# A change to a kernel

A Trainium2 kernel in raw Bass. Each change is traced through the code before it is run; then its result is given, and at the end why.

## The inputs

From the reference program:

~~~python
kernel_name = 'mk_adj_preln_d4_adj_r2_2b6bec'
~~~

The reference program's inputs, by name, type and shape:

~~~text
x: float32 [8192, 128]
adj: int32 [8192, 8192]
L0_gnn_W: float32 [128, 128]
L0_gnn_a: float32 [256, 1]
L1_gnn_W: float32 [128, 128]
L1_gnn_a: float32 [256, 1]
L2_gnn_W: float32 [128, 128]
L2_gnn_a: float32 [256, 1]
L3_gnn_W: float32 [128, 128]
L3_gnn_a: float32 [256, 1]
~~~

## The kernel

This version passes the check below. Parts that the changes do not touch are left out, as marked.

~~~python
from contextlib import ExitStack
import numpy as np
import concourse.bass as bass
from concourse import mybir
P = 128
F = 128
N = 8192
BLOCKS = 4
W = P * BLOCKS
GROUPS = N // W
LAST = GROUPS - 1
KT = N // P
CHUNKS = 4
JC = KT // CHUNKS
WORDS = W // 16
# ... lines 16 to 19 left out
PT = 8
PIECES = KT // PT * BLOCKS
QP = PIECES // CHUNKS
ADJ_RING = 4
BIN_RING = 8
# ... lines 25 to 30 stand in the diff
ALPHA = 0.2
EPS = 1e-5
THR = 1e-4
LIFT = 2.0 ** 64
STEEP = 4.0
# ... lines 36 to 40 left out
ONE_SWEEP = (1, 2)
EARLY = KT - 2 * BLOCKS
# ... lines 43 to 45 left out
F16 = mybir.dt.float16
U16 = mybir.dt.uint16
U8 = mybir.dt.uint8
I32 = mybir.dt.int32
ALU = mybir.AluOpType
# ... lines 51 to 56 stand in the diff
        self.tiles = slice(0, EARLY) if early else slice(0, KT)
        self.rows = slice(0, BLOCKS) if early else slice(0, KT)
        self.maximum = n + 1 if layer < 3 else n + 3
WHOLE = {0: Start(0, 0), 3: Start(5, 3)}
SOON = {1: Start(1, 1, True), 2: Start(3, 2, True)}
LATE = {1: Start(2, 1), 2: Start(4, 2)}
class Rows:
    def __init__(self, layer, value, unit=False, into=None):
        self.layer, self.value, self.unit = layer, value, unit
        self.blocks = 1 if unit else BLOCKS
        self.parity = 0 if unit else value % 2
        self.half = value if unit else value // 2
        self.tiles = bass.ds(value, 1) if unit else slice(value * BLOCKS, (value + 1) * BLOCKS)
        self.into = bass.ds(into, 1) if unit and into is not None else self.tiles
        self.to = REPROJECT if unit else layer + 1
        self.swept = None if unit else layer * GROUPS + value
        self.two = not unit and value == 0 and layer in ONE_SWEEP
        self.final = not unit and value == LAST and layer == LAYERS - 1
        self.by_dma = not unit and layer < 3 and value < LAST
# ... lines 76 to 81 stand in the diff
    def at(self, base):
        self.base, self.n = base, 0
    def did(self, ins):
        self.n += 1
        ins.then_inc(self.sem, 1)
# ... lines 87 to 91 left out
def need(eng, sem, n):
    if n > 0:
        eng.wait_ge(sem, n)
def every_group(layer, body, tail):
    groups = [Rows(layer, v) for v in range(GROUPS)]
    before = Rows(layer - 1, LAST) if layer in ONE_SWEEP else None
    for v, g in enumerate(groups):
        body(g, groups[v - 1] if v else before)
    if layer + 1 not in ONE_SWEEP:
        tail(groups[-1])
def values_made(layer, tile, again=False):
    base = {0: 0, 1: KT, 2: 2 * KT + EARLY, 3: 3 * KT + 2 * EARLY}[layer]
    return (base + (KT if again else 0) + tile) // SUB + 1
def ahead(v, c):
    return (v, c + LEAD) if c + LEAD < CHUNKS else (v + 1, c + LEAD - CHUNKS)
def build(nc, x, adj, ws, avs, out):
# ... lines 108 to 118 left out
    adj_pieces = adj.rearrange("(g h p o) (k c) -> g k h o p c", h=2, p=P, o=2, c=PT * P)
    degree_rows = nc.dram_tensor("degree_rows", (N,), F32).ap()
    with ExitStack() as ctx:
# ... lines 122 to 125 left out
        def sem(name):
            return ctx.enter_context(nc.semaphore(name))
        bits = sb("bits", [P, GROUPS, KT, WORDS], U16)
        vals = sb("vals", [P, KT, F + 2], F32)
        wh1 = sb("wh1", [P, KT + 1, F + 2], F32)
        mask = sb("mask", [P, 2, JC, W], U8)
        adj_int = sb("adj_int", [P, ADJ_RING, PT * P], I32)
        adj_pairs = sb("adj_pairs", [P, BIN_RING // 2, PT * P], F16)
# ... lines 134 to 147 left out
        packer = sb("packer", [P, BLOCKS, WORDS], F16)
# ... lines 149 to 157 left out
        R = sb("R", [P, KT], F32)
# ... lines 159 to 164 left out
        degree_parts = sb("degree_parts", [P, KT, KT // PT], F32)
# ... lines 166 to 180 left out
        nm = sb("nm", [P, BLOCKS], F32)
        acc = [ps(f"acc{k}", [P, 2, 512]) for k in range(2)]
        ps_bc = ps("ps_bc", [P, 512])
        ps_wh = ps("ps_wh", [P, 2, 512])
        ps_pack = ps("ps_pack", [P, 512])
# ... lines 186 to 191 stand in the diff
        wh = wh1[:, 0:KT, 0:F]
        wh_and_spare = wh1[:, :, 0:F]
        ps_tr = ps_wh[:, 0, :]
        ps_s = ps_wh[:, 1, :]
        ps_mean = ps_wh[:, 1, 2 * P:2 * P + F]
        projected = ps_wh[:, :, 0:2 * (F + 2)].rearrange("p a (b f) -> p a b f", b=2)
        mask_words = flat(mask).bitcast(U16).rearrange("p (a b k w) -> p a b k w", a=2, b=JC, k=PLANES)
        adj_bytes = flat(adj_pairs).bitcast(U8).rearrange("p (r c o) -> p r c o", c=PT * P, o=2)
        after_layer_0 = flat(adj_pairs).bitcast(F32)
# ... lines 201 to 208 left out
        late_sums = [ps_pack[:, b * (F + 2):(b + 1) * (F + 2)] for b in range(3)] + [ps_bc[:, 0:F + 2]]
        ps_row_late = ps_tr
        h_halves = flat(h).bitcast(U16).rearrange("p (b f o) -> p b f o", b=BLOCKS, o=2)
        hT_halves = flat(hT).bitcast(U16).rearrange("p (b f o) -> p b f o", b=BLOCKS, o=2)
        halves, turned = flat(hT).bitcast(U16), flat(h).bitcast(U16)
        summed_up = h
        vals_of_trip = after_layer_0[:, 1024:1024 + TRIP * (F + 1)].rearrange("p (t f) -> p t f", t=TRIP)
        validb_of_trip = flat(adj_pairs).bitcast(BF16)[:, 2 * 1600:2 * 1600 + TRIP]
        mask_of_unit = flat(adj_int).bitcast(BF16)[:, 0:TRIP * P].rearrange("p (t i) -> p t i", i=P)
        q_of_unit = flat(q)[:, 0:TRIP * P].rearrange("p (n i) -> p n i", i=P)
        kept_of_unit = flat(q).bitcast(U8)[:, 8 * TRIP * P:9 * TRIP * P].rearrange("p (t i) -> p t i", i=P)
        nothing = packer[:, :, :].rearrange("p b w -> p (b w)")
# ... lines 221 to 233 left out
        wT_done = sem("wT_done")
        wT_copied = sem("wT_copied")
        wa_done = sem("wa_done")
        wa_copied = sem("wa_copied")
        adj_in = [sem(f"adj_in{k}") for k in range(ADJ_RING)]
# ... lines 239 to 244 stand in the diff
        smax_ready = sem("smax_ready")
        S_ready = sem("S_ready")
        numbered = sem("numbered")
        h_mean_ready = sem("h_mean_ready")
        mean_done = sem("mean_done")
# ... lines 250 to 282 left out
        x_in_0 = [sem(f"x_in_0_{c}") for c in range(CHUNKS)]
# ... lines 284 to 330 left out
        block = ctx.enter_context(nc.Block())
        @block.sync
        def _(sp):
            def load_x(c):
                t = slice(c * JC, (c + 1) * JC)
# ... lines 336 to 351 stand in the diff
                sp.dma_start(xin[:, :, :], by_group(sources[k])[v]).then_inc(x_in[k][v % 2], 16)
            def store(g):
                sp.wait_ge(x_new[g.layer], g.value + 1)
                sp.dma_start(by_group(targets[g.layer])[g.value], xnew[:, :, :]).then_inc(x_out[g.layer][g.parity], 16)
            def load_next_rows(g):
                sp.wait_ge(x_out[g.layer][g.parity], g.half * 16 + 16)
                load_rows(g.layer, g.value + 1)
            def turn_halves(g):
                n = g.layer * LAST + g.value + 1
                sp.wait_ge(halves_ready, 2 * n)
                sp.dma_start_transpose(turned.rearrange("p (n r) -> p n r", r=P), halves[:, :]).then_inc(turned_in, 16)
            def store_r(k):
                sp.wait_ge(rT_copied, k + 1)
                sp.dma_start(rows[k], r_rows).then_inc(rows_out, 16)
                sp.wait_ge(rows_out, 16 * (k + 1))
# ... lines 367 to 387 stand in the diff
            def turn_degrees():
                sp.wait_ge(degree_ready, 1)
                sp.dma_start(degree_rows.rearrange("(h p o) -> p h o", p=P, o=2),
                             degree[:, :].rearrange("p (h o) -> p h o", o=2)).then_inc(degree_out, 16)
                sp.wait_ge(degree_out, 16)
                sp.dma_start(degree[:, :], degree_rows.rearrange("(t p) -> p t", p=P), allow_slow_non_contiguous=True)\
                    .then_inc(degree_in, 16)
            def transfers(g, before):
                if g.layer == 1 and g.value == 4:
                    turn_degrees()
                if g.two:
                    store(before)
                    all_stored(before.layer)
# ... lines 401 to 403 left out
                if g.value < LAST:
                    load_row(g.layer, g.value + 1)
                if g.layer == 2 and g.value == 0:
                    sp.wait_ge(wh_ready[2], GROUPS)
                    sp.dma_start(whole(wh2), wh).then_inc(redo_stored, 16)
                if g.value > 0:
                    store(before)
                    load_next_rows(before)
                    if before.by_dma:
                        turn_halves(before)
            def store_halves(g):
                for a in range(2):
                    m = slice(2 * a, 2 * a + 2)
                    sp.wait_ge(half_new, a + 1)
                    sp.dma_start(by_group(targets[g.layer])[g.value][:, m, :], xnew[:, m, :]).then_inc(half_out, 16)
            for k in range(LAYERS):
# ... lines 420 to 423 left out
                if last:
                    sp.wait_ge(x_out[k][0], 16 * (GROUPS // 2))
                    sp.wait_ge(x_out[k][1], 16 * (GROUPS // 2 - 1))
                    sp.wait_ge(half_out, 2 * 16)
                elif k + 1 not in ONE_SWEEP:
                    all_stored(k)
                if k == 2:
                    sp.wait_ge(redo_known, 1)
                    units = sp.value_load(redo_counts[0:1, 0:1], min_val=1, max_val=KT)
                    spare = sp.value_load(redo_counts[0:1, 2:3], min_val=0, max_val=KT)
                    with sp.Fori(0, units) as u:
                        sp.wait_ge(redo_stored, u * 16 + 16)
                        sp.dma_start(xin[:, 0, :], by_tile(xs)[u]).then_inc(unit_x_in, 16)
                        sp.dma_start(wh_rows[:, :], by_tile(wh2)[u]).then_inc(unit_wh_in, 16)
                        sp.wait_ge(unit_x_new, u + 1)
                        sp.dma_start(by_tile(x3)[(u + spare) % (KT + 1)], xnew[:, 0, :]).then_inc(redo_stored, 16)
                    sp.wait_ge(redo_stored, units * 16 + 16)
        @block.gpsimd
        def _(pool):
# ... lines 443 to 446 left out
            nc.gpsimd.memset(packer[:, :, :], 0.0).then_inc(consts_ready, 1)
# ... lines 448 to 452 left out
            for h in range(2):
                for m in range(4):
                    nc.gpsimd.affine_select(out=packer[:, h, :], in_=packer[:, h, :], compare_op=ALU.not_equal,
                                            fill=float(2 ** (4 * h + m)), base=-WORDS * m,
                                            pattern=[[-1, WORDS]], channel_multiplier=1).then_inc(consts_ready, 1)
# ... lines 458 to 466 left out
            for n, to in enumerate([scales(st)[0][:, :] for st in starts] + [found[:, 0:1], found[:, 1:2], S[:, :]]):
                pool.wait_ge(smax_ready, n + 1)
                nc.gpsimd.partition_all_reduce(to, smax[:, :], P, RMAX).then_inc(S_ready, 1)
                if n == LATE[1].n:
                    for t in range(KT):
                        nc.gpsimd.memset(number[:, t:t + 1], float(t + 1)).then_inc(numbered, 1)
                    pool.wait_ge(adj_packed, GROUPS * PIECES)
                    nc.gpsimd.memset(packer[:, :, :], 0.0).then_inc(nothing_ready, 1)
        @block.vector
        def _(dve):
# ... lines 477 to 481 left out
            def variance(st, g, n):
# ... lines 483 to 492 left out
                else:
                    nc.vector.tensor_scalar(ve[:, m], ve[:, m], 1.0 / F, EPS, ALU.mult, ALU.add)\
                        .then_inc(var_ready[g.to], 1)
            def normal_scales(st, g, n):
                m = slice(0, g.blocks)
                if n == 0:
                    dve.wait_ge(sd_ready[g.to], g.value + 1)
# ... lines 500 to 510 left out
                else:
                    nc.vector.scalar_tensor_tensor(nm[:, m], mean2[:, m], -0.5, rs[:, m], ALU.mult, ALU.mult)\
                        .then_inc(norm_ready[g.to], 1)
# ... lines 514 to 587 left out
            def start_of_layer(st):
                if st.layer == 0:
                    unpack(Rows(st.layer, 0), 0)
# ... lines 591 to 593 left out
                if st.layer == 3:
                    unpack(Rows(st.layer, 0), 0)
# ... lines 596 to 614 left out
            def planes(words, buf):
                for b in range(PLANES):
                    op, amount = (ALU.logical_shift_left, 6 - b) if b <= 6 else (ALU.logical_shift_right, 1)
                    last = nc.vector.tensor_scalar(mask_words[:, buf, :, b, :], words, amount, ONES, op,
                                                   ALU.bitwise_and)
# ... lines 620 to 626 stand in the diff
                for j in range(JC):
                    t = c * JC + j
                    row, R_ = rrow[:, g.parity, :], R
                    if g.two:
                        st = SOON[g.layer] if t < EARLY else LATE[g.layer]
                        row, R_ = (row, R_early) if t < EARLY else (rrow_late, R)
# ... lines 633 to 641 left out
                    need(dve, q_used, g.swept * KT + t + 1 - RING)
                    nc.vector.scalar_tensor_tensor(q[:, j % RING, :], row, column(R_, t), mask[:, c % 2, j, :],
# ... lines 644 to 647 left out
            def both_parts(to, g, c):
                steps(nc.vector.tensor_tensor(by_halves(to), acc[g.parity][:, :, c:2 * (F + 2):F + 2],
                                              by_halves(factor[:, :]), ALU.mult))
                steps.did(nc.vector.tensor_tensor(to[:, 0:3], to[:, 0:3], ps_pack[:, c:3 * (F + 2):F + 2], ALU.add))
                steps.did(nc.vector.tensor_tensor(to[:, 3:4], to[:, 3:4], ps_bc[:, c:c + 1], ALU.add))
# ... lines 653 to 709 left out
            def new_rows(g, n):
                if n == 0:
                    dve.wait_ge(x_in[g.layer][g.parity], g.half * 16 + 16)
# ... lines 713 to 717 left out
                elif n == 0:
                    dve.wait_ge(elu_neg, g.swept - GROUPS + 1)
                    steps.did(nc.vector.scalar_tensor_tensor(o[:, :, :], o[:, :, :], 0.0, xin[:, :, :],
                                                             ALU.max, ALU.add))
                else:
                    dve.wait_ge(elu_exp, g.swept - GROUPS + 1)
# ... lines 724 to 875 left out
            def sweep(g, before):
                if g.value > 0:
                    loads = GROUPS // 2 - 1 + g.parity
                    dve.wait_ge(row_in[g.parity], (g.half + (g.parity + loads * g.layer)) * 16)
# ... lines 880 to 898 left out
            def last_halves(g):
# ... lines 900 to 919 left out
                dve.wait_ge(x_in[g.layer][g.parity], g.half * 16 + 16)
# ... lines 921 to 936 left out
            for k in range(LAYERS):
# ... lines 938 to 940 left out
                if k == 2:
# ... lines 942 to 944 left out
                    with dve.Fori(0, units) as value:
                        u = Rows(2, value, unit=True)
# ... lines 947 to 955 left out
        def _(pe):
# ... lines 957 to 960 left out
            last.then_inc(wT_done, 1)
            pe.wait_ge(wT_copied, 1)
            for k in range(LAYERS):
                last = nc.tensor.matmul(ps_s[:, 2 * k:2 * k + 2], wT[:, k, :], a_sb[:, k, :], start=True, stop=True)
# ... lines 965 to 981 stand in the diff
                if i == JC // BLOCKS - 1:
                    pe.wait_ge(norm_by_pool, c + 1)
                else:
                    pe.wait_ge(norm_ready[0], c * (JC // BLOCKS - 1) + i + 1)
                need(pe, hT_ready[0], v - 1)
# ... lines 987 to 990 left out
            def first_project(v):
                pe.wait_ge(hT_ready[0], v + 1)
                need(pe, wh_ready[0], v - 1)
# ... lines 994 to 998 left out
            for v in range(GROUPS):
                if v + 1 < GROUPS:
                    first_transposes(v + 1)
                first_project(v)
                if v == QP:
                    pack(0, 0)
# ... lines 1005 to 1008 left out
            def spread(columns, to):
                for b in range(columns.shape[1]):
                    last = nc.tensor.matmul(to[:, b * P:(b + 1) * P], columns[:, b:b + 1].broadcast_to([P, P]),
                                            ident[:, :], start=True, stop=True)
                return last
            def turn_r(k, to):
                nc.tensor.transpose(to[0:KT, 0:P], r[:, :], ident[:, :]).then_inc(rT_done, 1)
# ... lines 1016 to 1021 left out
            def last_tiles(g):
                for a in range(2):
                    for t in range(KT - RING, KT):
                        if a == 0:
                            pe.wait_ge(q_ready, g.swept * KT + (t + 1))
                        for b in (2 * a, 2 * a + 1):
                            to, _ = sums(g, t, b)
                            last = nc.tensor.matmul(to, q[:, t % RING, b * P:(b + 1) * P], vals[:, t, 0:width(g.layer)],
                                                    start=False, stop=(t == KT - 1), skip_group_check=True)
                    last.then_inc(half_summed, 1)
            def chunk(g, c, between):
                for j in range(JC):
                    t = c * JC + j
# ... lines 1035 to 1042 left out
                    pe.wait_ge(q_ready, g.swept * KT + (t + 1))
                    for b in range(BLOCKS):
                        to, first = sums(g, t, b)
                        last = nc.tensor.matmul(to, q[:, j % RING, b * P:(b + 1) * P], vals[:, t, 0:width(g.layer)],
                                                start=first, stop=(t == KT - 1 or g.two and t == EARLY - 1), skip_group_check=True)
# ... lines 1048 to 1055 stand in the diff
                for b in range(g.blocks):
                    last = nc.tensor.transpose(ps_tr[:, b * P:(b + 1) * P], h[:, b, :], ident[:, :])
                last.then_inc(tr_done[g.to], 1)
            def project(g):
                pe.wait_ge(hT_ready[g.to], g.value + 1)
# ... lines 1061 to 1063 left out
                last.then_inc(wh_done[g.to], 1)
            def sweep(g, before):
                need(pe, acc_free, g.swept - 1)
                def between(t):
                    if before and before.layer < 3:
                        if t == (36 if g.two else 52) and not before.by_dma:
                            transposes(before)
                        if t == (39 if g.two else 57):
                            project(before)
                    if g.value == 0 and not g.two and t == 7:
                        pe.wait_ge(row_ready, WHOLE[g.layer].n + 1)
                        turn_r(g.layer, ps_bc)
                    if g.last and t == 23:
                        pe.wait_ge(r_ready, SOON[g.layer + 1].n + 1)
                        spread(r_early[:, :], ps_bc).then_inc(row_done, 1)
# ... lines 1079 to 1086 left out
                for c in range(CHUNKS):
# ... lines 1088 to 1092 left out
            def trip_of_unit(u, i):
                p = u.value * TRIPS + i
                pe.wait_ge(unit_mask_ready, p + 1)
                for t in range(TRIP):
                    nc.tensor.matmul(counts_of_unit, mask_of_unit[:, t, :], validb_of_trip[:, t:t + 1],
                                     start=False, stop=False, skip_group_check=True)
                for t in range(TRIP):
                    pe.wait_ge(unit_q_ready, p * TRIP + (t + 1))
                    last = nc.tensor.matmul(acc[0][:, 0, 0:F + 1], q_of_unit[:, t, :], vals_of_trip[:, t, :],
                                            start=False, stop=False, skip_group_check=True)
                last.then_inc(unit_q_used, 1)
            for k in range(LAYERS):
                if k in WHOLE:
                    mean_row(k)
                    pe.wait_ge(r_ready, WHOLE[k].n + 1)
                    spread(r[:, 0:BLOCKS], ps_bc).then_inc(row_done, 1)
                every_group(k, sweep, last_tail)
                if k == 2:
                    pe.wait_ge(acc_free, 3 * GROUPS)
# ... lines 1112 to 1115 left out
                    with pe.Fori(0, units) as value:
                        u = Rows(2, value, unit=True)
                        nc.tensor.matmul(acc[0][:, 0, 0:P], nothing, nothing, start=True, stop=False,
                                         skip_group_check=True)
                        pe.wait_ge(unit_columns, value + 1)
                        spread(columns_2[:, :], ps_bc).then_inc(unit_row_done, 1)
                        with pe.Fori(0, trips) as i:
                            trip_of_unit(u, i)
                        nc.tensor.matmul(acc[0][:, 0, 0:P], nothing, nothing, start=False, stop=True,
                                         skip_group_check=True).then_inc(unit_swept, 1)
                        transposes(u)
                        project(u)
# ... lines 1128 to 1142 stand in the diff
            def first_deviations(c):
                t = slice(c * JC, (c + 1) * JC)
                act.wait_ge(var_ready[0], c + 1)
                nc.scalar.activation(sd_0[:, t], ve_0[:, t], ACT.Sqrt).then_inc(sd_ready[0], 1)
            def first_hT(v):
                act.wait_ge(tr_done[0], v + 1)
                need(act, wh_done[0], v - 1)
                nc.scalar.activation(hT_0[v % 2][:, :, :], turned_0[v % 2][:, :].rearrange("p (b f) -> p b f", b=BLOCKS),
                                     ACT.Relu, accum_out=h_sum[:, v:v + 1]).then_inc(hT_ready[0], 1)
            def first_wh(v):
                act.wait_ge(wh_done[0], v + 1)
                t = slice(v * BLOCKS, (v + 1) * BLOCKS)
                nc.scalar.activation(wh[:, t, :].rearrange("p (a b) f -> p a b f", a=2),
                                     projected_0[v % 2][:, :, :, 0:F], ACT.Copy)
                nc.scalar.activation(s[:, :, t].rearrange("p c (a b) -> p a b c", a=2),
                                     projected_0[v % 2][:, :, :, F:F + 2], ACT.Copy).then_inc(wh_ready[0], 1)
# ... lines 1159 to 1164 left out
            nc.scalar.activation(wT[:, :, :], ps_tr[:, :].rearrange("p (k f) -> p k f", k=LAYERS), ACT.Copy)\
                .then_inc(wT_copied, 1)
            act.wait_ge(wa_done, 1)
            nc.scalar.activation(w_sb[:, :, F:F + 2], ps_s[:, 0:8].rearrange("p (k c) -> p k c", k=LAYERS), ACT.Copy)\
                .then_inc(wa_copied, 1)
            first_deviations(1)
            act.wait_ge(consts_ready, CONSTS)
            for v in range(GROUPS):
                first_hT(v)
                if v > 0:
                    first_wh(v - 1)
# ... lines 1176 to 1184 stand in the diff
                t = st.tiles
                act.wait_ge(shift_ready, 3 * st.n + 1)
                nc.scalar.activation(r_[:, :], t2[:, st.rows], ACT.Exp, scale=ALPHA - 1.0).then_inc(r_ready, 1)
                act.wait_ge(shift_ready, 3 * st.n + 2)
                nc.scalar.activation(D_[:, t], s[:, 1, t], ACT.Exp, scale=ALPHA, bias=shift_[:, 1:2]).then_inc(D_ready, 1)
                act.wait_ge(shift_ready, 3 * st.n + 3)
                nc.scalar.activation(R_[:, t], s[:, 1, t], ACT.Exp, scale=1.0 - ALPHA, bias=shift_[:, 0:1])\
# ... lines 1192 to 1195 left out
            def copy_row(st, to, ps_row):
                act.wait_ge(row_done, st.n + 1)
                nc.scalar.activation(to, ps_row[:, :], ACT.Copy).then_inc(row_ready, 1)
            def copy_turned_r(k, ps_r):
                act.wait_ge(rT_done, k + 1)
                nc.scalar.activation(r_rows, ps_r[0:KT, 0:P], ACT.Copy).then_inc(rT_copied, 1)
            def weights_of_columns(n, tiles):
                act.wait_ge(floored, n)
                nc.scalar.activation(wh1[:, tiles, F + 1], s2_floored[:, tiles], ACT.Exp, scale=-STEEP)\
# ... lines 1205 to 1208 left out
            def values(st, t0, t1, used_by):
                act.wait_ge(D_lifted, st.n + 1)
                for t in range(t0, t1):
                    act.wait_ge(q_used, used_by.swept * KT + t + 1)
                    n = width(st.layer)
                    last = nc.scalar.activation(vals[:, t, 0:n], wh1[:, t, 0:n], ACT.Copy,
                                                scale=scales(st)[4][:, t:t + 1])
                    if t % SUB == SUB - 1:
                        last.then_inc(vals_ready, 1)
            def scaled_sums(g):
                act.wait_ge(x_in[g.layer][g.parity], g.half * 16 + 16)
                act.wait_ge(scales_ready, g.swept + 1)
                by = early4 if g.two else rec4
                for b in range(BLOCKS):
                    at = (b % 2) * (F + 2)
                    last = nc.scalar.activation(o[:, b, :], acc[g.parity][:, b // 2, at:at + F], ACT.Copy,
                                                scale=by[:, b:b + 1])
                last.then_inc(acc_free, 1)
            def elu(g):
                n = g.swept - GROUPS + 1
                act.wait_ge(elu_arg, n)
                nc.scalar.activation(e[:, :, :], o[:, :, :], ACT.Relu, scale=-1.0).then_inc(elu_neg, 1)
                act.wait_ge(elu_neg, n)
                nc.scalar.activation(e[:, :, :], e[:, :, :], ACT.Exp, scale=-1.0).then_inc(elu_exp, 1)
            def deviations(g):
                m = slice(0, g.blocks)
                act.wait_ge(var_ready[g.to], g.value + 1)
                nc.scalar.activation(sd[:, m], ve[:, m], ACT.Sqrt).then_inc(sd_ready[g.to], 1)
            def normalised(g):
                act.wait_ge(norm_ready[g.to], g.value + 1)
                for b in range(g.blocks):
                    last = nc.scalar.activation(h[:, b, :], xnew[:, b, :], ACT.Relu, bias=nm[:, b:b + 1],
                                                scale=rs[:, b:b + 1])
                last.then_inc(h_ready[g.to], 1)
                if g.by_dma:
                    act.wait_ge(h_ready[g.to], g.value + 1)
                    for i in range(2):
                        nc.scalar.activation(halves[:, i * W:(i + 1) * W].rearrange("p (b f) -> p b f", b=BLOCKS),
                                             h_halves[:, :, :, i], ACT.Copy).then_inc(halves_ready, 1)
            def join_halves(g):
                n = g.layer * LAST + g.value + 1
                act.wait_ge(turned_in, 16 * n)
                for i in range(2):
                    last = nc.scalar.activation(hT_halves[:, :, :, i],
                                                turned[:, i * W:(i + 1) * W].rearrange("p (b r) -> p b r", b=BLOCKS),
                                                ACT.Copy)
                last.then_inc(hT_ready[g.to], 1)
                if g.layer == 1:
                    return
                act.wait_ge(hT_ready[g.to], g.value + 1)
                if g.layer == 0:
                    last = nc.scalar.activation(summed_up[:, :, :], hT[:, :, :], ACT.Copy,
                                                accum_out=h_sum[:, g.value:g.value + 1])
                else:
                    for b in range(BLOCKS):
                        last = nc.scalar.activation(summed_up[:, b, :], hT[:, b, :], ACT.Copy, accum_out=h_sum[:, g.tile(b)])
                last.then_inc(h_summed, 1)
                act.wait_ge(h_summed, g.layer // 2 * LAST + g.value + 1)
            def copy_hT(g):
                if g.by_dma:
                    join_halves(g)
                    return
                act.wait_ge(tr_done[g.to], g.value + 1 if g.unit else 1)
                if g.layer < 2:
                    nc.scalar.activation(hT[:, :, :], ps_tr[:, :].rearrange("p (b f) -> p b f", b=BLOCKS), ACT.Copy,
                                         accum_out=h_sum[:, g.value:g.value + 1]).then_inc(hT_ready[g.to], 1)
                    return
                for b in range(g.blocks):
                    last = nc.scalar.activation(hT[:, b, :], ps_tr[:, b * P:(b + 1) * P], ACT.Copy,
                                                accum_out=h_sum[:, g.tile(b)])
                last.then_inc(hT_ready[g.to], 1)
            def copy_wh(g):
                act.wait_ge(wh_done[g.to], g.value + 1)
                if g.layer == 2 and not g.unit and g.value == 0:
                    act.wait_ge(redo_stored, 16)
                if g.unit:
                    nc.scalar.activation(wh_and_spare[:, g.into, :], projected[:, 0, 0:1, 0:F], ACT.Copy)
                    nc.scalar.activation(s[:, :, g.into].rearrange("p c b -> p b c"), projected[:, 0, 0:1, F:F + 2],
                                         ACT.Copy).then_inc(wh_ready[g.to], 1)
                    return
                nc.scalar.activation(wh[:, g.tiles, :].rearrange("p (a b) f -> p a b f", a=2),
                                     projected[:, :, :, 0:F], ACT.Copy)
# ... lines 1291 to 1304 stand in the diff
                    outputs_of(before, due)
                if g.value == 0 and not g.two:
                    due.append((6, lambda: copy_turned_r(g.layer, ps_bc)))
                if g.last:
                    st = SOON[g.layer + 1]
                    due.append((6, lambda: exponentials(st)))
                    if st.layer == 2:
                        due.append((6, lambda: weights_of_columns(1, slice(0, EARLY))))
                    due.append((QP + 5, lambda: copy_row(st, rrow[:, 0, :], ps_bc)))
                    for i, t0, t1 in ((2 * QP, 0, 24), (2 * QP + 3, 24, 36), (3 * QP + 4, 36, 52), (4 * QP, 52, EARLY)):
                        due.append((i, lambda t0=t0, t1=t1: values(st, t0, t1, g)))
                if g.two:
                    st = LATE[g.layer]
                    behind = Rows(g.layer - 1, LAST)
                    due.append((4 * QP, lambda: exponentials(st)))
                    due.append((4 * QP, lambda: factors(g.layer)))
                    if st.layer == 2:
                        due.append((4 * QP, lambda: weights_of_columns(2, slice(EARLY, KT))))
                    due.append((4 * QP, lambda: values(st, EARLY, KT, behind)))
                    due.append((4 * QP, lambda: copy_row(st, rrow_late, ps_row_late)))
                    due.append((4 * QP, lambda: copy_turned_r(g.layer, ps_tr)))
                    due.append((4 * QP, lambda: values(st, 0, EARLY, g)))
                due.sort(key=lambda d: d[0])
# ... lines 1328 to 1344 stand in the diff
                act.wait_ge(x_in[g.layer][g.parity], g.half * 16 + 16)
                for a in range(2):
                    m = slice(2 * a, 2 * a + 2)
                    act.wait_ge(half_scale, a + 1)
                    for b in (2 * a, 2 * a + 1):
                        at = (b % 2) * (F + 2)
                        last = nc.scalar.activation(o[:, b, :], acc[g.parity][:, a, at:at + F], ACT.Copy,
                                                    scale=rec4[:, b:b + 1])
                    last.then_inc(half_scaled, 1)
                    act.wait_ge(half_arg, a + 1)
                    nc.scalar.activation(e[:, m, :], o[:, m, :], ACT.Relu, scale=-1.0).then_inc(half_neg, 1)
                    act.wait_ge(half_neg, a + 1)
                    nc.scalar.activation(e[:, m, :], e[:, m, :], ACT.Exp, scale=-1.0).then_inc(half_exp, 1)
            def last_tail(g):
# ... lines 1359 to 1363 left out
                scaled_sums(g)
# ... lines 1365 to 1370 left out
                if g.layer == 2:
                    act.wait_ge(tau_ready, 1)
                    nc.scalar.activation(w_tau[:, :], s2_floored[:, :], ACT.Exp, scale=-STEEP).then_inc(w_tau_ready, 1)
                if g.layer < 3:
                    deviations(g)
                    normalised(g)
                    copy_hT(g)
                    copy_wh(g)
                if g.layer == 2:
                    table_of_exp(2)
            def rows_of_unit(u):
                act.wait_ge(unit_row_done, u.value + 1)
                nc.scalar.activation(rrow[:, 0, 0:2 * P], ps_bc[:, 0:2 * P], ACT.Copy).then_inc(unit_row_ready, 1)
            def trip_of_unit(u, i):
                p = u.value * TRIPS + i
                nc.scalar.activation(vals_of_trip[:, :, :], vals[:, bass.ds(i * TRIP, TRIP), 0:F + 1], ACT.Copy)
                act.wait_ge(unit_unpacked, p + 1)
                block_of_unit = u.value % BLOCKS
                nc.scalar.activation(mask_of_unit[:, :, :], mask[:, 0, 0:TRIP, bass.ds(block_of_unit * P, P)], ACT.Copy)\
                    .then_inc(unit_mask_ready, 1)
                act.wait_ge(unit_q_used, p + 1)
            def outputs_of_unit(u):
# ... lines 1393 to 1397 left out
                nc.scalar.activation(e[:, 0, :], o[:, 0, :], ACT.Relu, scale=-1.0).then_inc(unit_elu_neg, 1)
                act.wait_ge(unit_elu_neg, u.value + 1)
                nc.scalar.activation(e[:, 0, :], e[:, 0, :], ACT.Exp, scale=-1.0).then_inc(unit_elu_exp, 1)
# ... lines 1401 to 1438 left out
~~~

## The check

Each version is built for the chip and then run in the instruction-level simulator with its race detector on. The run must end, and the outputs must be finite and agree with the reference within bounds. A version can fail by a data race, a semaphore race, a deadlock, NaN or inf, wrong values, a read of memory that it has not written, or a refusal by the build. The simulator fills memory that was never written with NaN and refuses most reads of bytes that still belong to an earlier tile.

## Change 1, to the kernel above

~~~diff
--- before.py
+++ after.py
@@ -25,6 +25,12 @@
 LEAD = 2
 BEGUN = 12
 FIRST_PACKS = {4: (0, 1), 20: (0, 2), 35: (0, 3), 49: (1, 0), 63: (1, 1)}
+FROM_4, TO_14 = 120, 456
+RUN = 2 * QP
+RUNS_AT = (26, 60)
+STREAM = [LEAD * QP, 48, 80] + [PIECES * g + 24 for g in range(3, LAST - 1)] + [464, 496, 512]
+SIGNS_AND_OUTPUTS = {2: (9, 22, 26, 32, 38), "run": (5, 16, 19, 26, 32), "one": (7, 18, 21, 27, 30)}
+TRANSFERS = {2: (14, 26, 30, 32), "run": (12, 17, 23, 25), "one": (12, 22, 25, 27)}
 PLANES = 8
 ONES = 0x4040
 MASK_VALUE = 64.0
@@ -51,6 +57,10 @@
 ACT = mybir.ActivationFunctionType
 AX = mybir.AxisListType
 RMAX = bass.bass_isa.ReduceOp.max
+def single_at(C):
+    if C <= FROM_4 // QP:
+        return 64 + (C - 6) * 14 + 13
+    return (C - 1) * JC - 1
 class Start:
     def __init__(self, n, layer, early=False):
         self.n, self.layer, self.early = n, layer, early
@@ -76,6 +86,27 @@
         self.last = not unit and value == LAST and layer + 1 in ONE_SWEEP
     def tile(self, b):
         return self.into if self.unit else slice(self.value * BLOCKS + b, self.value * BLOCKS + b + 1)
+def in_run(G):
+    return FROM_4 <= G < TO_14
+def kind(g):
+    return g.value if g.value == 2 else "run" if FROM_4 <= STREAM[g.value] < TO_14 - RUN else "one"
+def pieces_of(g):
+    return range(STREAM[g.value], STREAM[g.value + 1])
+def buffer_of_pair(G):
+    pair = G // 2
+    return (pair - FROM_4 // 2) % BIN_RING if in_run(G) else pair % (BIN_RING // 2)
+def freed_by(G):
+    pair, ring = G // 2, BIN_RING // 2
+    if in_run(G):
+        first = pair - FROM_4 // 2 < BIN_RING
+        if first and buffer_of_pair(G) >= ring:
+            return 0
+        before = pair - ring if first else pair - BIN_RING
+    else:
+        before = pair - BIN_RING if 0 <= G - TO_14 < 2 * ring else pair - ring
+    return 2 * (before + 1)
+def singles_before(C):
+    return C if C * QP < FROM_4 else C - (TO_14 - FROM_4) // QP
 class Steps:
     def __init__(self, eng, sem):
         self.eng, self.sem, self.base, self.n = eng, sem, 0, 0
@@ -186,6 +217,12 @@
         def flat(t):
             names = "abc"[:len(t.shape) - 1]
             return t[tuple(slice(None) for _ in t.shape)].rearrange(f"p {' '.join(names)} -> p ({' '.join(names)})")
+        spare_pairs = bits[:, GROUPS - 2:GROUPS, :, :].rearrange("p v t w -> p (v t w)").bitcast(F16)\
+            .rearrange("p (r c) -> p r c", c=PT * P)
+        spare_bytes = bits[:, GROUPS - 2:GROUPS, :, :].rearrange("p v t w -> p (v t w)").bitcast(U8)\
+            .rearrange("p (r c o) -> p r c o", c=PT * P, o=2)
+        words_of_run = spare_pairs[:, 3, :].bitcast(U16)
+        all_words = bits[:, :, :, :].rearrange("p v t w -> p (v t w)")
         o, h, wT = xnew, e, hT
         r_rows = e[0:KT, 0, :]
         R_early, D_early = tau, recs
@@ -239,6 +276,8 @@
         adj_binary = sem("adj_binary")
         adj_packed = sem("adj_packed")
         bits_ready = sem("bits_ready")
+        words_copied = sem("words_copied")
+        words_turned = sem("words_turned")
         degree_ready = sem("degree_ready")
         degree_out = sem("degree_out")
         degree_in = sem("degree_in")
@@ -336,16 +375,17 @@
                 sp.dma_start(x_rows_0[:, t, :], whole(x)[:, t, :]).then_inc(x_in_0[c], 16)
             load_x(0)
             load_x(1)
-            def load_piece(v, n):
-                need(sp, adj_binary, v * PIECES + n + 1 - ADJ_RING)
+            def load_piece(G):
+                v, n = G // PIECES, G % PIECES
+                need(sp, adj_binary, G + 1 - ADJ_RING)
                 sp.dma_start(adj_int[:, n % ADJ_RING, :], adj_pieces[v, n // BLOCKS, n % BLOCKS // 2, n % 2])\
                     .then_inc(adj_in[n % ADJ_RING], 16)
             for i in range(ADJ_RING):
-                load_piece(0, i)
+                load_piece(i)
             load_x(2)
             load_x(3)
             for i in range(ADJ_RING, LEAD * QP):
-                load_piece(0, i)
+                load_piece(i)
             sources = [x, xs, xs, x3[0:N, :]]
             targets = [xs, xs, x3[0:N, :], out]
             def load_rows(k, v):
@@ -367,21 +407,30 @@
             def load_row(k, v):
                 need(sp, q_ready, (k * GROUPS + v - 1) * KT)
                 sp.dma_start(rrow[:, v % 2, :], rows_by_group[k, v].partition_broadcast(P)).then_inc(row_in[v % 2], 16)
+            def turn_words(G):
+                n = (G - FROM_4) // RUN + 1
+                sp.wait_ge(words_copied, 2 * n)
+                sp.dma_start_transpose(all_words[:, G // QP * JC * WORDS:(G // QP + 2) * JC * WORDS]
+                                       .rearrange("p (n r) -> p n r", r=P), words_of_run).then_inc(words_turned, 16)
             def transfers_and_pieces(g, before):
-                for i in range(PIECES):
-                    if g.value < LAST and i == 12:
+                row, stored, turned_, rows_ = TRANSFERS[kind(g)]
+                pieces = pieces_of(g)
+                for i in range(max(PIECES, len(pieces))):
+                    if g.value < LAST and i == row:
                         if before is None:
                             store_r(0)
                         load_row(0, g.value + 1)
-                    if before and i == 22:
+                    if before and i == stored:
                         store(before)
-                    if before and i == 25:
+                    if before and i == turned_:
                         turn_halves(before)
-                    if before and i == 27:
+                    if before and i == rows_:
                         load_next_rows(before)
-                    v, c = ahead(g.value, i // QP)
-                    if v <= LAST:
-                        load_piece(v, c * QP + i % QP)
+                    if i < len(pieces):
+                        G = pieces[i]
+                        if in_run(G - RUN - ADJ_RING) and (G - FROM_4) % RUN == ADJ_RING:
+                            turn_words(G - RUN - ADJ_RING)
+                        load_piece(G)
             def all_stored(k):
                 for b in range(2):
                     sp.wait_ge(x_out[k][b], 16 * (GROUPS // 2))
@@ -620,7 +669,11 @@
                 return last
             def unpack(g, c):
                 if g.layer == 0:
-                    dve.wait_ge(bits_ready, g.value * CHUNKS + (c + 1))
+                    C = g.value * CHUNKS + c
+                    if in_run(C * QP):
+                        dve.wait_ge(words_turned, 16 * ((C * QP - FROM_4) // RUN + 1))
+                    else:
+                        dve.wait_ge(bits_ready, singles_before(C) + 1)
                 planes(bits[:, g.value, c * JC:(c + 1) * JC, :], c % 2).then_inc(mask_ready, 1)
             def chunk(g, c, between):
                 dve.wait_ge(mask_ready, g.swept * CHUNKS + (c + 1))
@@ -965,17 +1018,36 @@
             last.then_inc(wa_done, 1)
             pe.wait_ge(wa_copied, 1)
             def pack(v, c):
-                if v == 0 and c == 0:
+                C = v * CHUNKS + c
+                if C == 0:
                     pe.wait_ge(consts_ready, CONSTS)
-                need(pe, bits_ready, v * CHUNKS + c)
+                if C * QP >= TO_14:
+                    pe.wait_ge(words_copied, (TO_14 - FROM_4) // QP)
+                need(pe, bits_ready, singles_before(C))
                 for i in range(0, QP, 2):
-                    pe.wait_ge(adj_binary, v * PIECES + (c * QP + i + 2))
+                    G = C * QP + i
+                    pe.wait_ge(adj_binary, G + 2)
                     for t in range(PT):
                         at = (i // BLOCKS * PT + t) * WORDS
                         last = nc.tensor.matmul(ps_pack[:, at:at + WORDS],
-                                                adj_pairs[:, i % BIN_RING // 2, t * P:(t + 1) * P],
+                                                adj_pairs[:, buffer_of_pair(G), t * P:(t + 1) * P],
                                                 packer[:, i % BLOCKS // 2, :], start=(i == 0 and t == 0),
                                                 stop=(i == QP - 2), skip_group_check=True)
+                    last.then_inc(adj_packed, 2)
+            def pack_run(G0):
+                if G0 == FROM_4:
+                    pe.wait_ge(bits_ready, FROM_4 // QP)
+                need(pe, words_copied, (G0 - FROM_4) // QP)
+                pe.wait_ge(adj_binary, G0 + RUN)
+                for i in range(0, RUN, 2):
+                    r = buffer_of_pair(G0 + i)
+                    pairs = adj_pairs[:, r, :] if r < BIN_RING // 2 else spare_pairs[:, r - BIN_RING // 2, :]
+                    pairs = pairs.rearrange("p (k b c) -> p k b c", k=2, b=BLOCKS)
+                    to, half = (ps_pack, ps_bc)[i // QP], i % QP // BLOCKS
+                    for b in range(BLOCKS):
+                        last = nc.tensor.matmul(to[b * WORDS:(b + 1) * WORDS, half * 2 * P:(half + 1) * 2 * P],
+                                                packer[:, i % BLOCKS // 2, :], pairs[:, :, b, :],
+                                                start=(i % BLOCKS == 0), stop=(i % BLOCKS == 2), skip_group_check=True)
                     last.then_inc(adj_packed, 2)
             def first_transposes(v):
                 c, i = v // (JC // BLOCKS), v % (JC // BLOCKS)
@@ -1048,8 +1120,14 @@
                     last.then_inc(q_used, 1)
                     if g.layer == 0 and g.value == 0 and t in FIRST_PACKS:
                         pack(*FIRST_PACKS[t])
-                    if g.layer == 0 and g.value > 0 and j == JC - 1 and ahead(g.value, c)[0] <= LAST:
-                        pack(*ahead(g.value, c))
+                    if g.layer == 0 and g.value > 0:
+                        for C in range(5, CHUNKS * GROUPS):
+                            if not in_run(C * QP) and single_at(C) == g.value * KT + t and C > 5:
+                                pack(C // CHUNKS, C % CHUNKS)
+                        if t in RUNS_AT:
+                            G0 = (g.value * CHUNKS + (3, 5)[RUNS_AT.index(t)]) * QP
+                            if in_run(G0):
+                                pack_run(G0)
                     between(t)
             def transposes(g):
                 pe.wait_ge(h_ready[g.to], g.value + 1)
@@ -1128,15 +1206,27 @@
                         pe.wait_ge(wh_ready[REPROJECT], value + 1)
         @block.scalar
         def _(act):
-            def binary(v, n):
-                act.wait_ge(adj_in[n % ADJ_RING], (v * (PIECES // ADJ_RING) + n // ADJ_RING) * 16 + 16)
-                need(act, adj_packed, v * PIECES + n // 2 * 2 + 2 - BIN_RING)
-                nc.scalar.activation(adj_bytes[:, n % BIN_RING // 2, :, n % 2], adj_int[:, n % ADJ_RING, :], ACT.Sign,
+            def binary(G):
+                v, n, r = G // PIECES, G % PIECES, buffer_of_pair(G)
+                act.wait_ge(adj_in[n % ADJ_RING], G // ADJ_RING * 16 + 16)
+                need(act, adj_packed, freed_by(G))
+                to = adj_bytes[:, r, :, n % 2] if r < BIN_RING // 2 else spare_bytes[:, r - BIN_RING // 2, :, n % 2]
+                if r == BIN_RING - 1 and n % 2 == 0:
+                    need(act, words_turned, (G - FROM_4) // RUN * 16)
+                nc.scalar.activation(to, adj_int[:, n % ADJ_RING, :], ACT.Sign,
                                      bias=threshold[:, 0:1],
                                      accum_out=degree_parts[:, v * BLOCKS + n % BLOCKS, n // BLOCKS:n // BLOCKS + 1])\
                     .then_inc(adj_binary, 1)
-            def words(v, c):
-                act.wait_ge(adj_packed, v * PIECES + (c + 1) * QP)
+            def copy_words(G0):
+                for a, ps_ in enumerate((ps_pack, ps_bc)):
+                    act.wait_ge(adj_packed, G0 + (a + 1) * QP)
+                    nc.scalar.activation(words_of_run[:, a * JC * WORDS:(a + 1) * JC * WORDS], ps_[:, :], ACT.Copy,
+                                         scale=2.0 ** 24).then_inc(words_copied, 1)
+            def words(C):
+                v, c = C // CHUNKS, C % CHUNKS
+                act.wait_ge(adj_packed, (C + 1) * QP)
+                if C * QP >= TO_14:
+                    act.wait_ge(words_turned, (TO_14 - FROM_4) // RUN * 16)
                 nc.scalar.activation(bits[:, v, c * JC:(c + 1) * JC, :],
                                      ps_pack[:, :].rearrange("p (t n) -> p t n", t=JC), ACT.Copy,
                                      scale=2.0 ** 24).then_inc(bits_ready, 1)
@@ -1176,9 +1266,9 @@
                 if v % BLOCKS == BLOCKS - 1 and v // BLOCKS + 2 < CHUNKS:
                     first_deviations(v // BLOCKS + 2)
                 if v < QP or v % 2 == 0:
-                    binary(0, v if v < QP else (v + QP) // 2)
+                    binary(v if v < QP else (v + QP) // 2)
                 if v == QP + 2:
-                    words(0, 0)
+                    words(0)
             first_wh(GROUPS - 1)
             def exponentials(st):
                 _, shift_, r_, R_, D_ = scales(st)
@@ -1291,14 +1381,16 @@
                 nc.scalar.activation(s[:, :, g.tiles].rearrange("p c (a b) -> p a b c", a=2),
                                      projected[:, :, :, F:F + 2], ACT.Copy).then_inc(wh_ready[g.to], 1)
             def outputs_of(g, due):
-                due.append((QP - 1, lambda: scaled_sums(g)))
+                by = kind(Rows(0, g.value + 1)) if g.layer == 0 and g.value < LAST else "one"
+                summed, deviated, normal, turned_back, projected_ = SIGNS_AND_OUTPUTS[by]
+                due.append((summed, lambda: scaled_sums(g)))
                 if g.layer > 0:
                     due.append((QP + 2, lambda: elu(g)))
                 if g.layer < 3:
-                    due.append((2 * QP + 2, lambda: deviations(g)))
-                    due.append((2 * QP + 5, lambda: normalised(g)))
-                    due.append((3 * QP + 3, lambda: copy_hT(g)))
-                    due.append((3 * QP + 6, lambda: copy_wh(g)))
+                    due.append((deviated, lambda: deviations(g)))
+                    due.append((normal, lambda: normalised(g)))
+                    due.append((turned_back, lambda: copy_hT(g)))
+                    due.append((projected_, lambda: copy_wh(g)))
             def sweep(g, before):
                 due = []
                 if before:
@@ -1328,17 +1420,19 @@
                 if g.layer == 0:
                     if g.value == 0:
                         for n in range(BEGUN, LEAD * QP):
-                            binary(0, n)
-                    for i in range(PIECES):
+                            binary(n)
+                    pieces = pieces_of(g)
+                    for i in range(max(PIECES, len(pieces))):
                         while due and due[0][0] <= i:
                             due.pop(0)[1]()
-                        if i % QP == 1:
-                            v, c = ahead(g.value, i // QP - 1) if i > 1 else (g.value, LEAD - 1)
-                            if v <= LAST:
-                                words(v, c)
-                        v, c = ahead(g.value, i // QP)
-                        if v <= LAST:
-                            binary(v, c * QP + i % QP)
+                        G = STREAM[g.value] + i
+                        if i < len(pieces) or g.value == LAST:
+                            if G % QP == 1 and G // QP <= CHUNKS * GROUPS and not in_run(G - QP):
+                                words(G // QP - 1)
+                            if in_run(G - RUN) and (G - FROM_4) % RUN == 0:
+                                copy_words(G - RUN)
+                        if i < len(pieces):
+                            binary(G)
                 for _, do in due:
                     do()
             def last_halves(g):
~~~

### Trace

1. The hunks in order.
- Constants: `FROM_4=120`, `TO_14=456`, `RUN=16`, the `STREAM` table and the due-position tables.
- `single_at` sets the PE position of a single chunk's pack.
- Helpers `in_run`, `buffer_of_pair`, `freed_by` and `singles_before` index adj_pairs slots and the counts of adj_packed and bits_ready.
- `spare_pairs`, `spare_bytes`, `words_of_run` and `all_words` are views of `bits`, the first three over groups 14 and 15.
- New semaphores are `words_copied` and `words_turned`.
- SP: `load_piece(G)`, `turn_words` (a DMA transpose into bits), and new transfer positions.
- DVE: `unpack` waits on words_turned or bits_ready.
- PE: `pack` re-indexed; `pack_run` writes ps_pack and ps_bc in 32-partition strips.
- PE chunk: calls pack at `single_at` positions and pack_run at t = 26 and 60.
- ACT: `binary(G)` may write spare rows; `copy_words` writes words_of_run; `words(C)` re-indexed.
- ACT prologue, `outputs_of` and `sweep`: new piece order and due positions.

2. Constants by hand. KT=64, JC=16, WORDS=32, PIECES=32, QP=8. STREAM is 16, 48, 80, then 32g+24 for g=3..13 (120, 152, ..., 440), then 464, 496, 512: 17 entries, so group 15 ends at 512. Runs start at 120, 136, ..., 440, which is (456-120)/16 = 21 runs. In the chunk loop, t=26 gives G0=32g+24 and t=60 gives 32g+40. Group 2 gives 88 and 104 (rejected), group 3 gives 120 and 136, group 13 gives 440 and 456 (the latter rejected). All 21 runs are issued exactly once.

3. Are all singles packed once? FIRST_PACKS covers C=0..5. C=6 sits at 77 (group 1, t=13) and C=14 at 189 (group 2, t=61). C=15..56 are runs. C=57 is at 56*16-1=895 (group 13, t=63), and C=63 at 991 (group 15, t=31). The adj_packed total is 512, which is what the Pool's `pool.wait_ge(adj_packed, GROUPS * PIECES)` expects.

4. Views. Groups 14 and 15 hold 2*64*32 = 4096 u16 per partition, four rows of 1024. Row 3 is chunks 62 and 63. Slots r=4..7 of a run map to spare rows 0..3, so r=7 is row 3. `words_of_run = spare_pairs[:, 3, :].bitcast(U16)` is the very same row. Two uses share it, so the order between them has to be shown in each direction.

5. Direction one: may `binary` overwrite row 3 before the transpose has read it? At r=7 with n even, `need(act, words_turned, (G - FROM_4) // RUN * 16)`: for G=150 (run 1) this is 16, the full completion of run 0's transpose. The odd piece follows on the same strict-FIFO ACT queue, after that wait. That line closes it.

6. Direction two: may `copy_words` overwrite row 3 before PE has read it as the rhs of slot 7? Run G0=120 takes pairs 60..67, and `(pair - FROM_4 // 2) % BIN_RING` gives r=0..7 for i=0, 2, ..., 14. At i=14 the operand is `spare_pairs[:, 3, :]`, and the four matmuls over b together read the whole row (k=2, b, c). `last.then_inc(adj_packed, 2)` stands inside the loop over i, so adj_packed is 122 after i=0, 128 after i=6, and 136 only after i=14.
ACT's copy is:
`act.wait_ge(adj_packed, G0 + (a + 1) * QP)` then `nc.scalar.activation(words_of_run[:, a * JC * WORDS:...`.
For a=0 the wait is for 128, and the write covers u16 columns 0..511 of row 3. At 128 the groups i=8, 10, 12 and 14 (16 matmuls) may still be ahead. The i=14 matmuls read row 3 columns 0..511: k=0 spans columns 0..511 over the four b.

7. Does something else hold ACT back? copy_words(120) is issued before binary(136), with i=16 in group 3. The earlier ACT items there are binary(135), whose freed_by for pair 67 is 0 as a first use, and the due items at 5 and 16. `deviations` waits on var_ready from DVE, which answers to the outputs of group 2 and not to pack_run(120). pack_run itself waits for `adj_binary, G0 + RUN` = 136, so PE begins only after ACT's last sign piece, and ACT may already be standing at its wait for 128. The Trainium skill's overview of the engines says they run in parallel unless a semaphore joins them; none joins the i=14 read to this write. Only the a=1 wait (136) covers that read, and it follows the a=0 write. The order is missing on every run, 120 to 440. The overwritten bytes would also spoil what PE reads if ACT gets there first.

8. Remaining places, first the strips. `to[b*WORDS:(b+1)*WORDS, ...]` starts at partitions 0, 32, 64, 96, with 256 fp32 columns per half and 512 per bank. The i=4 start clears has_written bits of the same bank and quadrant, but half 0 has finished at i=2 and its data stay. This is legal.

9. ps_pack is read by ACT for a=0 while PE writes ps_bc: these are different banks. The next run waits `need(pe, words_copied, (G0 - FROM_4) // QP)`, which is 2 for G0=136, so both banks are free by then. In the printed layer-0 code ps_bc's other uses are at group 0 t=7, group 15 t=23 and the initial spread, away from runs.

10. Slots at the borders. G=120, r=0: freed_by uses pair 60-4=56, which held 56%4=0. G=456 (pair 228): slot 0, before = 220, the last run's slot 0. Both agree.

11. Could the build or a deadlock come earlier? turn_words(120) is issued at G=140, before that load, and waits words_copied 2. copy_words(120) comes before binary(136) on ACT, and needs binaries only to 135. pack_run(136) needs binary through 151; binary(150) needs words_turned 16, already issued by SP. No cycle. The last transpose (440) is issued at G=460 into chunks 55 and 56; single words from C=57 on wait for words_turned 336 = 21*16, so chunks 62 and 63 are not written early.

12. Transpose sizes are 128 partitions by 1024 two-byte elements, SBUF to SBUF, and every printed transpose is issued from SP, so no second transposing stream appears.

13. Weighing: slots, counts and order elsewhere hold. The fault is the first `copy_words` activation in each run, released by half a run's count, writing the first half of spare row 3 while PE's slot-7 matmuls that read it have no order against it. The forecast is a write-after-read race between ACT and PE on SBUF, first possible in run 120, which the race detector would be expected to report ahead of any comparison of values.

Verdict before the run: it fails with a data race (chance of passing: 5 in 100).

### Result

The version deadlocked.

~~~text
DeadlockException: Deadlock detected!
simulate(): machine quiescent with 66 timeline(s) still parked — deadlock:
  core 0 I-16625: parked on SemWait { wait: SyncWait { sync_type: semaphore, id: 113, ant_name: Some("adj_binary"), wait_mode: sem_ge_imm, wait_value: Some(80), wait_reg: None }, receive_overhead_ns: 29 }
  core 0 I-1729: parked on SemWait { wait: SyncWait { sync_type: semaphore, id: 121, ant_name: Some("smax_ready"), wait_mode: sem_ge_imm, wait_value: Some(2), wait_reg: None }, receive_overhead_ns: 35 }
~~~

## Trying a fix

The shown `adj_binary` wait for 80 is PE's in `pack(2, 1)`, C = 9, G = 78; the `smax_ready` line is Pool's, waiting downstream. The new `single_at(9)` is 64 + 3 * 14 + 13 = 119, group 1, t = 55. ACT signs 48 to 79 there, but the changed loop pops `copy_wh` at i = 30, before `binary(78)` and `binary(79)`. It waits for `wh_done` of `project(before)`, which PE issues at t = 57. So `adj_binary` stays at 78. The pack formerly stood at t = 63. A repair must sign 79 before that wait; position 32 does, keeping the new packs. Group 2's C = 14 (t = 61) and groups 13 to 15 are clear. The race of step 6 lies behind it: both `copy_words` waits must count the whole run.

~~~diff
--- before.py
+++ after.py
@@ -30,5 +30,5 @@
 RUNS_AT = (26, 60)
 STREAM = [LEAD * QP, 48, 80] + [PIECES * g + 24 for g in range(3, LAST - 1)] + [464, 496, 512]
-SIGNS_AND_OUTPUTS = {2: (9, 22, 26, 32, 38), "run": (5, 16, 19, 26, 32), "one": (7, 18, 21, 27, 30)}
+SIGNS_AND_OUTPUTS = {2: (9, 22, 26, 32, 38), "run": (5, 16, 19, 26, 32), "one": (7, 18, 21, 27, 32)}
 TRANSFERS = {2: (14, 26, 30, 32), "run": (12, 17, 23, 25), "one": (12, 22, 25, 27)}
 PLANES = 8
@@ -1220,5 +1220,5 @@
             def copy_words(G0):
                 for a, ps_ in enumerate((ps_pack, ps_bc)):
-                    act.wait_ge(adj_packed, G0 + (a + 1) * QP)
+                    act.wait_ge(adj_packed, G0 + RUN)
                     nc.scalar.activation(words_of_run[:, a * JC * WORDS:(a + 1) * JC * WORDS], ps_[:, :], ACT.Copy,
                                          scale=2.0 ** 24).then_inc(words_copied, 1)
~~~

With 32, ACT signs 78 and 79 from slots freed at adj_packed 72, PE passes t = 55 and reaches `project` at t = 57, and `copy_wh` follows. Stable sorting keeps it before later entries at 32. Waiting for G0 + RUN adds no cycle, since `pack_run` waits for nothing that ACT issues later, and it orders the slot-7 read before the write. The remaining risk is a due position in group 2 or a run against left-out DVE lines. Chance of passing: 80 in 100.

The patched version passed the check.

The pass confirms that position 32 ends the hang with both edits in; the patched version was not run on a chip. No run tested the `G0 + RUN` edit alone. It gives up the first copy's overlap with the run's second half, and the due position of `copy_wh` moves to 32 under every "one", which lets signs pass it only in groups 1 and 14 of layer 0. "A repair must sign 79 before that wait" is too strong: packing C = 9 after t = 57 would also do. "Waiting downstream" guesses at left-out lines.

## Why change 1 failed

Engine queues are in order: the Trainium skill gives ScalarE strict FIFO and matmuls in program order. A wait must therefore not stand ahead of work that its own signal depends on. Packing that chunk at t=63, after the projection at t=57, protected the old order. A chip would hang too (not run). For the race, a counted wait orders only the reads up to its count; before the change ACT wrote its words to no buffer that PE's packing reads.

The trace in hindsight. Step 11 went wrong: "No cycle." It walked only the runs, the first in group 3. Step 3 placed singles 6 and 14 but never computed C=9, nor set any pack against the ACT due list. Comparing t=55 with `if t == (39 if g.two else 57):`, and piece 79 (i=31) with due 30, shows the cycle.

Step 3 also credits `FIRST_PACKS` with C=0..5; it holds 1..5, and C=0 is the prologue's `pack(0, 0)`.

The race of steps 6 and 7 is sound from the code for a run packed at t=60, such as 136: its copy is the first ACT item of the next group, and no ACT item before it waits for that pack. For a run packed at t=26 in groups 3 to 12, such as 120, `deviations` is popped ahead of the copy, and when its `var_ready` comes is set by left-out DVE lines that may themselves wait for later PE tiles. So "missing on every run" in step 7 and "first possible in run 120" in step 13 are not shown. Every run lies in group 3 or later, beyond the hang, so the failing run never reached the race. The patched version does not have it: `act.wait_ge(adj_packed, G0 + RUN)` now precedes each copy. Step 13's "slots, counts and order elsewhere hold" is false for the same reason as step 11, and its forecast failed because a certain deadlock in group 1 comes first.

To carry over. When a wait on one engine is moved earlier in an interleaved schedule, check for each moved position that the work it awaits is not queued, on the other engine, behind a wait for something the first engine issues later; walk the singles as well as the new batch form.
